# A change to a kernel

A Trainium2 kernel in Tile for eight cores. Each change is traced through the code before it is run; then its result is given, and at the end why.

## The kernel

This version passes the check below.

~~~python
import contextlib
import numpy as np
import ml_dtypes
from concourse import bass, mybir
F32 = mybir.dt.float32
BF16 = mybir.dt.bfloat16
ALU = mybir.AluOpType
ACT = mybir.ActivationFunctionType
GROUPS = [list(range(8))]
CORES = ("core_a", "core_b", "hbm")
EPS = 1e-5
TWO_PI = 2.0 * np.pi
MAGIC = float(1.5 * 2**23)
def input_shard_spec():
    h = (CORES, None)
    return {
        "L0_attn_x": (CORES, None, None),
        "L0_attn_log_A_real": h,
        "L0_attn_A_imag": h,
        "L0_attn_C_re": h,
        "L0_attn_C_im": h,
        "L0_attn_log_dt": (CORES,),
        "L0_attn_D": (CORES,),
    }
def _bf(a):
    return np.ascontiguousarray(a).astype(ml_dtypes.bfloat16)
def _fwd(pos):
    f = np.arange(128)[None, :].astype(np.float64)
    re = np.cos(TWO_PI * f * pos / 256)
    im = -np.sin(TWO_PI * f * pos / 256)
    im[:, 0] = np.cos(np.pi * pos[:, 0])
    return np.concatenate([re, im], axis=1)
def _c0():
    c = np.zeros((128, 84))
    c[:32, 0:32] = np.eye(32)
    c[:, 32:48] = 32.0 * np.arange(16)
    c[:, 48] = 1.0
    c[:, 49:81] = np.arange(32)
    return _bf(c)
def _cdft():
    m = np.arange(128)[:, None].astype(np.float64)
    f = m
    mt = m.T
    g1 = 2 * np.cos(TWO_PI * f * mt / 256) / 256
    g1[0] = 1.0 / 256
    g2 = -g1
    g2[0] = np.cos(np.pi * mt[0]) / 256
    g3 = -2 * np.sin(TWO_PI * f * mt / 256) / 256
    g3[0] = 0
    return _bf(np.concatenate([_fwd(m), g1, g2, g3, np.eye(128)], axis=1))
def _cph():
    b = np.arange(32)[:, None].astype(np.float64)
    c = np.zeros((64, 4, 256))
    for o in range(4):
        c[:32, o] = _fwd(128.0 + 32 * o + b)
        c[32:, o] = _fwd(32.0 * o + b)
    return _bf(c.reshape(64, 1024))
def kernel(tc, ins, outs):
    nc = tc.nc
    V, S, G, T = nc.vector, nc.scalar, nc.gpsimd, nc.tensor
    I = {k.replace("L0_attn_", "a_").replace("L0_ffn_", "f_"): v for k, v in ins.items()}
    out = outs[0]
    c0_d = nc.inline_tensor(_c0(), name="c0t")
    cd_d = nc.inline_tensor(_cdft(), name="cdft")
    cp_d = nc.inline_tensor(_cph(), name="cph")
    with (
        tc.sbuf_pool(name="sb", bufs=1) as sb,
        tc.sbuf_pool(name="wk", bufs=2) as wk,
        tc.psum_pool(name="psA", bufs=3) as psA,
        tc.psum_pool(name="psB", bufs=2) as psB,
        tc.psum_pool(name="psC", bufs=2) as psC,
        tc.psum_pool(name="psY", bufs=1) as psY,
    ):
        def pa(shape, dt=F32, name="pa"):
            return psA.tile(shape, dt, name=name, tag="A")
        def pb(shape, dt=F32, name="pb"):
            return psB.tile(shape, dt, name=name, tag="B")
        def py(shape, dt=F32, name="py"):
            return psY.tile(shape, dt, name=name, tag="Y")
        def pc(shape, dt=F32, name="pc"):
            return psC.tile(shape, dt, name=name, tag="C")
        def st(shape, dt=F32, name="t"):
            return sb.tile(shape, dt, name=name, tag=name)
        prm = [st([32, 64], BF16, f"prm{i}") for i in range(4)]
        c0 = st([128, 84], BF16, "c0")
        ldt = st([128, 16], BF16, "ldt")
        x = st([128, 4, 256], BF16, "x")
        dd = st([64, 32], BF16, "dd")
        cd = st([128, 768], BF16, "cd")
        cp = st([64, 4, 256], BF16, "cp")
        nc.gpsimd.dma_start(
            out=ldt[:], in_=I["a_log_dt"][:].rearrange("(g d) -> g d", g=2).unsqueeze(1).to_broadcast([2, 64, 16])
        )
        nc.sync.dma_start(out=prm[0][:], in_=I["a_log_A_real"][:, :])
        nc.scalar.dma_start(out=c0[:], in_=c0_d[:, :])
        nc.sync.dma_start(out=prm[1][:], in_=I["a_A_imag"][:, :])
        nc.sync.dma_start(out=prm[2][:], in_=I["a_C_re"][:, :])
        nc.sync.dma_start(out=prm[3][:], in_=I["a_C_im"][:, :])
        nc.gpsimd.dma_start(out=x[:], in_=I["a_x"][0].rearrange("(c p) h -> p c h", p=128))
        nc.sync.dma_start(out=cd[:], in_=cd_d[:, :])
        nc.sync.dma_start(out=cp[:], in_=cp_d[:, :].rearrange("p (o f) -> p o f", o=4))
        nc.sync.dma_start(out=dd[32:33, :], in_=I["a_D"][:].unsqueeze(0))
        lnw = st([128, 256], BF16, "lnw")
        lnb = st([128, 256], BF16, "lnb")
        nc.gpsimd.dma_start(out=lnw[:], in_=I["a_ln_w"][:].partition_broadcast(128))
        nc.gpsimd.dma_start(out=lnb[:], in_=I["a_ln_b"][:].partition_broadcast(128))
        bt = st([36, 128], BF16, "bt")
        nc.sync.dma_start(out=bt[0:32, :], in_=I["f_b1"][:, :].rearrange("e (j p) -> (e j) p", p=128))
        nc.sync.dma_start(out=bt[32:34, :], in_=I["f_ln_g"][:].rearrange("(k p) -> k p", p=128))
        nc.sync.dma_start(out=bt[34:36, :], in_=I["f_ln_b"][:].rearrange("(k p) -> k p", p=128))
        b2 = st([8, 256], BF16, "b2")
        nc.sync.dma_start(out=b2[:], in_=I["f_b2"][:, :])
        rw = st([128, 2, 8], BF16, "rw")
        nc.gpsimd.dma_start(out=rw[:], in_=I["f_rW"][:, :].rearrange("(k p) e -> p k e", p=128))
        rb = st([128, 8], BF16, "rb")
        nc.gpsimd.dma_start(out=rb[:], in_=I["f_rb"][:].partition_broadcast(128))
        w1 = st([128, 8, 2, 512], BF16, "w1")
        w2 = st([128, 8, 4, 256], BF16, "w2")
        for e in range(8):
            nc.sync.dma_start(out=w1[:, e], in_=I["f_W1"][e].rearrange("(k p) f -> p k f", p=128))
            nc.sync.dma_start(out=w2[:, e], in_=I["f_W2"][e].rearrange("(j p) h -> p j h", p=128))
        id32 = c0[0:32, 0:32]
        fa = cd[:, 0:256]
        g1, g2, g3, ident = (cd[:, 256 + 128 * i : 384 + 128 * i] for i in range(4))
        halfpi = st([128, 1], name="halfpi")
        V.memset(halfpi[:], TWO_PI / 4)
        mhalf = st([128, 4], name="mhalf")
        V.memset(mhalf[:], -0.5)
        dum = st([128, 4], name="dum")
        order = contextlib.ExitStack()
        ET = mybir.EngineType
        order.enter_context(tc.manual_schedule(engines={ET.DVE, ET.Activation, ET.Pool}))
        S.activation(dum[:, 0:1], halfpi[:], ACT.Exp)
        def stats(src, name, n):
            mv = st([128, n, 2], name=name + "mv")
            for i in range(n):
                s6 = wk.tile([128, 6], F32, name=name + "s6", tag="s6", bufs=8)
                V.bn_stats(s6[:], src(i))
                V.bn_aggr(mv[:, i, :], s6[:])
            return mv
        def rsq(mv, name, n, scale=1.0, eps=EPS):
            r = st([128, n], name=name + "r")
            ve = st([128, n], name=name + "ve")
            V.tensor_scalar(ve[:], mv[:, :, 1], scale, eps, ALU.mult, ALU.add)
            G.tensor_tensor(r[:], ve[:], mhalf[:, 0:n], ALU.pow)
            return r
        pT = pc([128, 4, 16], name="pT")
        pT2 = pc([128, 4, 16], name="pT2")
        for i in range(4):
            for g in range(2):
                T.matmul(
                    (pT if i < 2 else pT2)[64 * g : 64 * g + 64, i, :],
                    lhsT=prm[i][:],
                    rhs=id32[:, 16 * g : 16 * g + 16],
                    start=True,
                    stop=True,
                )
        dt = st([128, 16], name="dt")
        S.activation(dt[:], ldt[:], ACT.Exp)
        ea = st([128, 16], name="ea")
        S.activation(ea[:], pT[:, 0, :], ACT.Exp)
        u = st([128, 16], name="u")
        V.scalar_tensor_tensor(u[:], pT[:, 1, :], 1.0 / TWO_PI, dt[:], ALU.mult, ALU.mult)
        dre = st([128, 16], name="dre")
        V.scalar_tensor_tensor(dre[:], ea[:], -1.0, dt[:], ALU.mult, ALU.mult)
        idx = c0[:, 32:81].unsqueeze(1).to_broadcast([128, 16, 49])
        t = st([128, 16, 49], name="tph")
        V.tensor_tensor(t[:], u[:].unsqueeze(2).to_broadcast([128, 16, 49]), idx, ALU.mult)
        ra = st([128, 16, 49], name="ra")
        G.tensor_tensor(ra[:], dre[:].unsqueeze(2).to_broadcast([128, 16, 49]), idx, ALU.mult)
        E = st([128, 16, 49], name="E")
        S.activation(E[:], ra[:], ACT.Exp)
        S.activation(dum[:, 1:2], E[:, 0, 0:1], ACT.Sin)
        rr = st([128, 16, 49], name="rr")
        V.tensor_scalar(rr[:], t[:], MAGIC, None, ALU.add)
        f = st([128, 16, 49], name="f")
        V.scalar_tensor_tensor(f[:], rr[:], MAGIC, t[:], ALU.subtract, ALU.subtract)
        af = st([128, 16, 49], name="af")
        V.scalar_tensor_tensor(af[:], f[:], -1.0, f[:], ALU.mult, ALU.max)
        cs = st([128, 2, 16, 49], name="cs")
        S.activation(cs[:, 1], f[:], ACT.Sin, scale=-TWO_PI * (1 - 1e-6))
        S.activation(cs[:, 0], af[:], ACT.Sin, bias=halfpi[:], scale=-TWO_PI * (1 - 1e-6))
        S.activation(dum[:, 2:3], cs[:, 0, 0, 0:1], ACT.Gelu)
        c4 = st([128, 3, 16], name="c4")
        V.tensor_copy(c4[:, 0, :], pT[:, 1, :])
        V.tensor_copy(c4[:, 1:3, :], pT2[:, 2:4, :])
        aimc, cr, ci = (c4[:, i, :] for i in range(3))
        a2 = st([128, 2, 16], name="a2")
        G.tensor_tensor(a2[:, 0, :], ea[:], ea[:], ALU.mult)
        G.tensor_tensor(a2[:, 1, :], aimc, aimc, ALU.mult)
        q = st([128, 4, 16], name="q")
        G.tensor_tensor(q[:, 0, :], ci, aimc, ALU.mult)
        G.tensor_tensor(q[:, 1, :], cr, ea[:], ALU.mult)
        G.tensor_tensor(q[:, 2, :], ci, ea[:], ALU.mult)
        G.tensor_tensor(q[:, 3, :], cr, aimc, ALU.mult)
        den = st([128, 16], name="den")
        G.tensor_tensor(den[:], a2[:, 0, :], a2[:, 1, :], ALU.add)
        qq = st([128, 2, 16], name="qq")
        G.tensor_tensor(qq[:, 0, :], q[:, 0, :], q[:, 1, :], ALU.subtract)
        G.tensor_tensor(qq[:, 1, :], q[:, 2, :], q[:, 3, :], ALU.add)
        inv = st([128, 16], name="inv")
        V.reciprocal(inv[:], den[:])
        qr = st([128, 16], name="qr")
        V.scalar_tensor_tensor(qr[:], qq[:, 0, :], 2.0, inv[:], ALU.mult, ALU.mult)
        qi = st([128, 16], name="qi")
        V.scalar_tensor_tensor(qi[:], qq[:, 1, :], -2.0, inv[:], ALU.mult, ALU.mult)
        mv1 = st([128, 4, 2], name="mv1")
        def xstats(cs_):
            for c in cs_:
                s6 = wk.tile([128, 6], F32, name="s6", tag="s6", bufs=8)
                V.bn_stats(s6[:], x[:, c, :])
                V.bn_aggr(mv1[:, c, :], s6[:])
        xstats((0, 1))
        ecs = st([128, 2, 16, 17], name="ecs")
        R = st([128, 2, 16, 2, 32], BF16, "R")
        for c, eng in ((1, V), (0, G)):
            V.tensor_tensor(ecs[:, c], cs[:, c, :, 0:17], E[:, :, 0:17], ALU.mult)
            eng.tensor_tensor(R[:, c, :, 0], cs[:, c, :, 17:49], E[:, :, 17:49], ALU.mult)
            S.copy(R[:, c, :, 1], R[:, c, :, 0])
        nr = ecs[:, 0, :, 16:17].rearrange("p h o -> p (h o)")
        ni = ecs[:, 1, :, 16:17].rearrange("p h o -> p (h o)")
        al = st([128, 4, 16], name="al")
        V.tensor_tensor(al[:, 1, :], ni, qi[:], ALU.mult)
        V.tensor_tensor(al[:, 3, :], ni, qr[:], ALU.mult)
        V.scalar_tensor_tensor(al[:, 0, :], nr, 1.0, qr[:], ALU.subtract, ALU.mult)
        V.scalar_tensor_tensor(al[:, 2, :], nr, 1.0, qi[:], ALU.subtract, ALU.mult)
        ab = st([128, 2, 16], name="ab")
        V.tensor_tensor(ab[:, 0, :], al[:, 0, :], al[:, 1, :], ALU.subtract)
        V.tensor_tensor(ab[:, 1, :], al[:, 2, :], al[:, 3, :], ALU.add)
        m1 = st([128, 2, 16, 16], name="m1")
        m2 = st([128, 2, 16, 16], name="m2")
        for i, m in enumerate((m1, m2)):
            V.tensor_tensor(
                m[:], ecs[:, :, :, 0:16], ab[:, i, :].unsqueeze(1).unsqueeze(3).to_broadcast([128, 2, 16, 16]), ALU.mult
            )
        L = st([128, 2, 16, 16], BF16, "L")
        V.tensor_tensor(L[:, 0], m1[:, 0], m2[:, 1], ALU.subtract)
        V.scalar_tensor_tensor(L[:, 1], m1[:, 1], -1.0, m2[:, 0], ALU.mult, ALU.subtract)
        xstats((2, 3))
        r1 = rsq(mv1, "n1", 4)
        x1 = st([128, 4, 256], BF16, "x1")
        def xnorm(cs_):
            for c in cs_:
                V.tensor_scalar(x1[:, c, :], x[:, c, :], mv1[:, c, 0:1], r1[:, c : c + 1], ALU.subtract, ALU.mult)
        kb = st([64, 16, 32], BF16, "kb")
        G.memset(kb[0:32, 0:4, :], 0.0)
        for g in range(2):
            pk = pc([64, 16, 16], name="pk")
            rows = slice(64 * g, 64 * g + 64)
            for h in range(16):
                for c in range(2):
                    T.matmul(
                        pk[:, h, :],
                        lhsT=R[rows, c, h].rearrange("p g b -> p (g b)"),
                        rhs=L[rows, c, h, :],
                        start=(c == 0),
                        stop=(c == 1),
                    )
            hs = slice(16 * g, 16 * g + 16)
            V.tensor_copy(kb[0:32, 4:16, hs], pk[0:32, :, 0:12].rearrange("p h a -> p a h"))
            S.copy(kb[32:64, :, hs], pk[32:64].rearrange("p h a -> p a h"))
            if g == 0:
                xnorm((0, 1))
        V.scalar_tensor_tensor(kb[32:33, 0, :], dd[32:33, :], 1.0, kb[32:33, 0, :], ALU.add, ALU.add)
        pf = pc([128, 2, 128], name="pf")
        for c in range(2):
            for o in range(4):
                T.matmul(
                    pf[:, c, :],
                    lhsT=cp[:, o, c * 128 : c * 128 + 128],
                    rhs=kb[:, o : o + 13 : 4, :],
                    start=(o == 0),
                    stop=(o == 3),
                )
        xf = st([128, 3, 4, 256], BF16, "xf")
        def spectrum(half):
            hs = slice(2 * half, 2 * half + 2)
            for c in range(2):
                p = pb([128, 2, 256], name="pxf")
                T.matmul(p[:], lhsT=fa[:, c * 128 : c * 128 + 128], rhs=x1[:, hs, :], start=True, stop=True)
                S.copy(xf[:, c, hs, :], p[:])
            G.tensor_copy(xf[:, 2, hs, :], xf[:, 0, hs, :])
        spectrum(0)
        ks = st([128, 2, 128], BF16, "ks")
        V.tensor_copy(ks[:, 0], pf[:, 0])
        S.copy(ks[:, 1], pf[:, 1])
        xnorm((2, 3))
        kall = st([128, 8, 256], BF16, "kall")
        with tc.collective(replica_groups=GROUPS, shared_outs=[kall[:]], sems=1) as cc:
            (recv,) = cc.sems
            inc = cc.remote_dma_broadcast_einops(
                kall[:], ks[:].rearrange("p c n -> p (c n)"), remote_sem=recv, repeat="R p f -> S p R f"
            )
            cc.wait_inc(recv, inc, acquire=[kall[:]])
        spectrum(1)
        pbt = pa([128, 36], name="pbt")
        T.matmul(pbt[:], lhsT=bt[:], rhs=ident[0:36, 0:36], start=True, stop=True)
        cols = st([128, 36], name="cols")
        S.copy(cols[:], pbt[:])
        kv = kall[:].rearrange("p r (c d h) -> p c d r h", c=2, d=4)
        x2 = st([128, 4, 256], F32, "x2")
        acc = st([128, 4, 256], F32, "acc")
        inverse = ((g1, g2), (g3, g3))
        def conv(c0_, n):
            y = py([128, n, 256], name="y")
            last = c0_ + n - 1
            steps = []
            def products(d, w, c, pr, lo, k):
                V.tensor_tensor(
                    pr[:, c].rearrange("p n (r h) -> p n r h", r=8),
                    xf[:, w + c, lo : lo + k, :].rearrange("p n (r h) -> p n r h", r=8),
                    kv[:, c, d].unsqueeze(1).to_broadcast([128, k, 8, 32]),
                    ALU.mult,
                )
            def pair(d, w, pr, lo):
                V.tensor_tensor(
                    pr[:, :, 0].rearrange("p c (r h) -> p c r h", r=8),
                    xf[:, w : w + 2, lo, :].rearrange("p c (r h) -> p c r h", r=8),
                    kv[:, :, d],
                    ALU.mult,
                )
            def invert(d, w, c, pr, k):
                T.matmul(
                    y[:, n - k : n, :],
                    lhsT=inverse[w][c],
                    rhs=pr[:, c],
                    start=(d == 0 and w == 0 and c == 0),
                    stop=(d == last and w == 1 and c == 1),
                    skip_group_check=True,
                )
            def step(d, w, c, box):
                lo = max(c0_ - d, 0)
                k = last - d - lo + 1
                if c == 0:
                    box.append(wk.tile([128, 2, k, 256], BF16, name="pr", tag=f"pr{k}{d >= 2}", bufs=6))
                pr = box[0]
                if k == 1:
                    if c == 0:
                        pair(d, w, pr, lo)
                        invert(d, w, 0, pr, k)
                        invert(d, w, 1, pr, k)
                else:
                    products(d, w, c, pr, lo, k)
                    invert(d, w, c, pr, k)
            for d in range(last + 1):
                k = last - d - max(c0_ - d, 0) + 1
                for w in range(2):
                    box = []
                    for c in range(2 if k > 1 else 1):
                        steps.append(lambda d=d, w=w, c=c, box=box: step(d, w, c, box))
            return y, steps
        pending = []
        def fill(k):
            for _ in range(min(k, len(pending))):
                pending.pop(0)()
        def chain(c0_, n, y, nm):
            mv2 = stats(lambda i: y[:, i, :], nm + "n2", n)
            r2 = rsq(mv2, nm + "n2", n)
            tt = st([128, n, 256], F32, nm + "tt")
            for i in range(n):
                V.scalar_tensor_tensor(tt[:, i, :], y[:, i, :], mv2[:, i, 0:1], lnw[:], ALU.subtract, ALU.mult)
            for i in range(n):
                V.scalar_tensor_tensor(tt[:, i, :], tt[:, i, :], r2[:, i : i + 1], lnb[:], ALU.mult, ALU.add)
            mv3 = stats(lambda i: tt[:, i, :], nm + "n3", n)
            r3 = rsq(mv3, nm + "n3", n)
            fill(2)
            xs = st([128, n, 256], F32, nm + "xs")
            for i in range(n):
                V.scalar_tensor_tensor(xs[:, i, :], tt[:, i, :], r3[:, i : i + 1], x[:, c0_ + i, :], ALU.mult, ALU.add)
            mv4 = stats(lambda i: xs[:, i, :], nm + "n4", n)
            r4b = rsq(mv4, nm + "n4b", n, 1.0 + EPS, EPS * EPS)
            fill(2)
            z0 = st([128, n, 256], BF16, nm + "z0")
            for i in range(n):
                V.tensor_scalar(z0[:, i, :], xs[:, i, :], mv4[:, i, 0:1], r4b[:, i : i + 1], ALU.subtract, ALU.mult)
            zT = st([128, 2, n * 128], BF16, nm + "zT")
            for k in range(2):
                pz = pc([128, n * 128], BF16, name="pz")
                for i in range(n):
                    T.transpose(pz[:, i * 128 : i * 128 + 128], z0[:, i, k * 128 : k * 128 + 128], ident)
                S.activation(zT[:, k, :], pz[:], ACT.Identity, bias=cols[:, 34 + k : 35 + k], scale=cols[:, 32 + k : 33 + k])
            r4 = rsq(mv4, nm + "n4", n)
            fill(3)
            c3 = st([128, n], name=nm + "c3")
            G.tensor_tensor(c3[:], mv3[:, :, 0], r3[:], ALU.mult)
            for i in range(n):
                G.tensor_scalar(
                    acc[:, c0_ + i, :], xs[:, i, :], mv4[:, i, 0:1], r4[:, i : i + 1], ALU.subtract, ALU.mult
                )
                G.tensor_scalar(x2[:, c0_ + i, :], xs[:, i, :], c3[:, i : i + 1], None, ALU.subtract)
            return zT
        def router(c0_, n, zT, nm):
            pl = pc([128, n, 8], name="pl")
            for i in range(n):
                for k in range(2):
                    T.matmul(pl[:, i, :], lhsT=zT[:, k, i * 128 : i * 128 + 128], rhs=rw[:, k, :], start=(k == 0), stop=(k == 1))
            sp = [128, n, 8]
            lg = st(sp, name=nm + "lg")
            V.tensor_tensor(lg[:], pl[:], rb[:].unsqueeze(1).to_broadcast(sp), ALU.add)
            mx = st(sp, name=nm + "mx")
            for i in range(n):
                V.max(mx[:, i, :], lg[:, i, :])
            sh = st(sp, name=nm + "sh")
            V.tensor_tensor(sh[:], lg[:], mx[:, :, 0:1].to_broadcast(sp), ALU.subtract)
            th = st(sp, name=nm + "th")
            S.activation(th[:], sh[:], ACT.Tanh, scale=0.5)
            mk = st(sp, name=nm + "mk")
            V.tensor_tensor(mk[:], lg[:], mx[:, :, 1:2].to_broadcast(sp), ALU.is_ge)
            om = st(sp, name=nm + "om")
            V.tensor_scalar(om[:], th[:], -1.0, 1.0, ALU.mult, ALU.add)
            V.reciprocal(om[:], om[:])
            ex = st(sp, name=nm + "ex")
            V.scalar_tensor_tensor(ex[:], th[:], 1.0, om[:], ALU.add, ALU.mult)
            Z = st([128, n], name=nm + "Z")
            V.reduce_sum(Z[:], ex[:], axis=mybir.AxisListType.X)
            em = st(sp, name=nm + "em")
            V.tensor_tensor(em[:], ex[:], mk[:], ALU.mult)
            s2 = st([128, n], name=nm + "s2")
            V.reduce_sum(s2[:], em[:], axis=mybir.AxisListType.X)
            dn = st([128, n], name=nm + "dn")
            V.scalar_tensor_tensor(dn[:], Z[:], 1e-8, s2[:], ALU.mult, ALU.max)
            V.reciprocal(dn[:], dn[:])
            wt = st(sp, name=nm + "wt")
            V.tensor_tensor(wt[:], em[:], dn[:].unsqueeze(2).to_broadcast(sp), ALU.mult)
            wtb = st(sp, BF16, nm + "wtb")
            V.tensor_copy(wtb[:], wt[:])
            pw = pc([8, n * 128], BF16, name="pw")
            for i in range(n):
                T.transpose(pw[:, i * 128 : i * 128 + 128], wtb[:, i, :], ident)
            wT = st([8, n * 128], BF16, nm + "wT")
            V.tensor_copy(wT[:], pw[:])
            pq = pc([128, n, 256], name="pq")
            for i in range(n):
                T.matmul(pq[:, i, :], lhsT=wT[:, i * 128 : i * 128 + 128], rhs=b2[:], start=True, stop=True)
            hs = slice(c0_, c0_ + n)
            V.tensor_tensor(acc[:, hs, :], acc[:, hs, :], pq[:], ALU.add)
            return wt
        def expert(c0_, n, e, zT, wt):
            hid = wk.tile([128, 4, n * 128], BF16, name="hid", tag=f"hid{n}", bufs=8 if n == 1 else 4)
            for j in range(4):
                ph = pa([128, n * 128], name="ph")
                for k in range(2):
                    T.matmul(ph[:], lhsT=w1[:, e, k, j * 128 : j * 128 + 128], rhs=zT[:, k, :], start=(k == 0), stop=(k == 1))
                S.activation(hid[:, j, :], ph[:], ACT.Gelu, bias=cols[:, e * 4 + j : e * 4 + j + 1])
            po = pb([128, n, 256], name="po")
            for i in range(n):
                for j in range(4):
                    T.matmul(po[:, i, :], lhsT=hid[:, j, i * 128 : i * 128 + 128], rhs=w2[:, e, j, :], start=(j == 0), stop=(j == 3))
            for i in range(n):
                a = acc[:, c0_ + i, :]
                V.scalar_tensor_tensor(a, po[:, i, :], wt[:, i, e : e + 1], a, ALU.mult, ALU.add)
        ov = out[:, :, :].rearrange("b (c p) h -> p b c h", p=128)
        def finish(c0_, n, nm):
            mv5 = stats(lambda i: acc[:, c0_ + i, :], nm + "n5", n)
            r5 = rsq(mv5, nm + "n5", n)
            fin = st([128, n, 256], BF16, nm + "fin")
            for i in range(n):
                a = acc[:, c0_ + i, :]
                V.tensor_scalar(a, a, mv5[:, i, 0:1], None, ALU.subtract)
                V.scalar_tensor_tensor(fin[:, i, :], a, r5[:, i : i + 1], x2[:, c0_ + i, :], ALU.mult, ALU.add)
            every = st([128, 8, n * 256], BF16, nm + "every")
            with tc.collective(replica_groups=GROUPS, shared_outs=[every[:]], sems=1) as cc:
                (recv,) = cc.sems
                inc = cc.remote_dma_broadcast_einops(
                    every[:], fin[:].rearrange("p c h -> p (c h)"), remote_sem=recv, repeat="R p f -> S p R f"
                )
                cc.wait_inc(recv, inc, acquire=[every[:]])
            ev = every[:].rearrange("p b (c h) -> p b c h", c=n)
            for i in range(n):
                for b in (0, 4):
                    nc.sync.dma_start(out=ov[:, b : b + 4, c0_ + i], in_=ev[:, b : b + 4, i])
        pieces = tuple((i, 1, f"p{i}") for i in range(4))
        zts, wts = [None] * 4, [None] * 4
        y, steps = conv(0, 1)
        for f_ in steps:
            f_()
        ynext, pending = conv(1, 1)
        zts[0] = chain(0, 1, y, "p0")
        fill(99)
        order.close()
        wts[0] = router(0, 1, zts[0], "p0")
        zts[1] = chain(1, 1, ynext, "p1")
        wts[1] = router(1, 1, zts[1], "p1")
        for i in range(4):
            for e in range(8):
                expert(i, 1, e, zts[i], wts[i])
                if e == 1 and i < 2:
                    y, pending = conv(i + 2, 1)
                    fill(99)
                    zts[i + 2] = chain(i + 2, 1, y, f"p{i + 2}")
                if e == 3 and i < 2:
                    wts[i + 2] = router(i + 2, 1, zts[i + 2], f"p{i + 2}")
            finish(i, 1, f"p{i}")
~~~

## The check

Each version is built for the chip and then run in the instruction-level simulator with its race detector on. The run must end, and the outputs must be finite and agree with the reference within bounds. A version can fail by a data race, a semaphore race, a deadlock, NaN or inf, wrong values, a read of memory that it has not written, or a refusal by the build. The simulator fills memory that was never written with NaN and refuses most reads of bytes that still belong to an earlier tile. Tile gives a tile its slot at its first write; tiles of one tag take their slots in the order in which the code first writes them, while other ready work may be reordered; a deadlock over slots is found when the kernel is built. The race detector takes semaphore waits and drains, with what follows from them, as order. Queue order serves between TensorE's matmuls and transposes, except in the row-tile case below; on another engine it does not order a compute instruction's write after an earlier compute instruction's read, whatever the distance. It also counts as data races, when nothing orders them, two engines on one PSUM bank and 32-partition quadrant, reads included; two matmuls from different row tiles of one tiling mode into one bank and quadrant; and two Pool instructions in which different Q7 cores both read or both write the same 16 partitions, the cores being counted from each operand's start partition. A wait on an engine's compute instruction covers its earlier compute instructions. Most reads of SBUF or PSUM bytes last written under another tensor's name are refused, padding included.

## Change 1, to the kernel above

~~~diff
--- before.py
+++ after.py
@@ -102,8 +102,8 @@
         nc.sync.dma_start(out=dd[32:33, :], in_=I["a_D"][:].unsqueeze(0))
         lnw = st([128, 256], BF16, "lnw")
         lnb = st([128, 256], BF16, "lnb")
-        nc.gpsimd.dma_start(out=lnw[:], in_=I["a_ln_w"][:].partition_broadcast(128))
-        nc.gpsimd.dma_start(out=lnb[:], in_=I["a_ln_b"][:].partition_broadcast(128))
+        nc.sync.dma_start(out=lnw[:], in_=I["a_ln_w"][:].partition_broadcast(128))
+        nc.sync.dma_start(out=lnb[:], in_=I["a_ln_b"][:].partition_broadcast(128))
         bt = st([36, 128], BF16, "bt")
         nc.sync.dma_start(out=bt[0:32, :], in_=I["f_b1"][:, :].rearrange("e (j p) -> (e j) p", p=128))
         nc.sync.dma_start(out=bt[32:34, :], in_=I["f_ln_g"][:].rearrange("(k p) -> k p", p=128))
@@ -111,9 +111,9 @@
         b2 = st([8, 256], BF16, "b2")
         nc.sync.dma_start(out=b2[:], in_=I["f_b2"][:, :])
         rw = st([128, 2, 8], BF16, "rw")
-        nc.gpsimd.dma_start(out=rw[:], in_=I["f_rW"][:, :].rearrange("(k p) e -> p k e", p=128))
+        nc.sync.dma_start(out=rw[:], in_=I["f_rW"][:, :].rearrange("(k p) e -> p k e", p=128))
         rb = st([128, 8], BF16, "rb")
-        nc.gpsimd.dma_start(out=rb[:], in_=I["f_rb"][:].partition_broadcast(128))
+        nc.sync.dma_start(out=rb[:], in_=I["f_rb"][:].partition_broadcast(128))
         w1 = st([128, 8, 2, 512], BF16, "w1")
         w2 = st([128, 8, 4, 256], BF16, "w2")
         for e in range(8):
@@ -242,6 +242,8 @@
         def xnorm(cs_):
             for c in cs_:
                 V.tensor_scalar(x1[:, c, :], x[:, c, :], mv1[:, c, 0:1], r1[:, c : c + 1], ALU.subtract, ALU.mult)
+        dd1 = st([64, 32], BF16, "dd1")
+        G.tensor_scalar(dd1[32:33, :], dd[32:33, :], 1.0, None, ALU.add)
         kb = st([64, 16, 32], BF16, "kb")
         G.memset(kb[0:32, 0:4, :], 0.0)
         for g in range(2):
@@ -261,17 +263,25 @@
             S.copy(kb[32:64, :, hs], pk[32:64].rearrange("p h a -> p a h"))
             if g == 0:
                 xnorm((0, 1))
-        V.scalar_tensor_tensor(kb[32:33, 0, :], dd[32:33, :], 1.0, kb[32:33, 0, :], ALU.add, ALU.add)
-        pf = pc([128, 2, 128], name="pf")
+        pf = [pc([128, 128], name=f"pf{c}") for c in range(2)]
         for c in range(2):
             for o in range(4):
                 T.matmul(
-                    pf[:, c, :],
+                    pf[c][:],
                     lhsT=cp[:, o, c * 128 : c * 128 + 128],
                     rhs=kb[:, o : o + 13 : 4, :],
                     start=(o == 0),
-                    stop=(o == 3),
-                )
+                    stop=False,
+                    skip_group_check=True,
+                )
+            T.matmul(
+                pf[c][:, 0:32],
+                lhsT=cp[32:33, 0, c * 128 : c * 128 + 128],
+                rhs=dd1[32:33, :],
+                start=False,
+                stop=True,
+                skip_group_check=True,
+            )
         xf = st([128, 3, 4, 256], BF16, "xf")
         def spectrum(half):
             hs = slice(2 * half, 2 * half + 2)
@@ -282,8 +292,8 @@
             G.tensor_copy(xf[:, 2, hs, :], xf[:, 0, hs, :])
         spectrum(0)
         ks = st([128, 2, 128], BF16, "ks")
-        V.tensor_copy(ks[:, 0], pf[:, 0])
-        S.copy(ks[:, 1], pf[:, 1])
+        V.tensor_copy(ks[:, 0], pf[0][:])
+        S.copy(ks[:, 1], pf[1][:])
         xnorm((2, 3))
         kall = st([128, 8, 256], BF16, "kall")
         with tc.collective(replica_groups=GROUPS, shared_outs=[kall[:]], sems=1) as cc:
@@ -400,30 +410,31 @@
             mx = st(sp, name=nm + "mx")
             for i in range(n):
                 V.max(mx[:, i, :], lg[:, i, :])
-            sh = st(sp, name=nm + "sh")
-            V.tensor_tensor(sh[:], lg[:], mx[:, :, 0:1].to_broadcast(sp), ALU.subtract)
-            th = st(sp, name=nm + "th")
-            S.activation(th[:], sh[:], ACT.Tanh, scale=0.5)
-            mk = st(sp, name=nm + "mk")
-            V.tensor_tensor(mk[:], lg[:], mx[:, :, 1:2].to_broadcast(sp), ALU.is_ge)
-            om = st(sp, name=nm + "om")
-            V.tensor_scalar(om[:], th[:], -1.0, 1.0, ALU.mult, ALU.add)
+            nb = st([128, 1], name=nm + "nb")
+            G.tensor_scalar(nb[:], mx[:, 0, 0:1], -0.5, None, ALU.mult)
+            th = st([128, 8], name=nm + "th")
+            S.activation(th[:], lg[:, 0], ACT.Tanh, scale=0.5, bias=nb[:])
+            mk = st([128, 8], name=nm + "mk")
+            G.tensor_scalar(mk[:], lg[:, 0], mx[:, 0, 1:2], None, ALU.is_ge)
+            om = st([128, 8], name=nm + "om")
+            G.tensor_scalar(om[:], th[:], -1.0, 1.0, ALU.mult, ALU.add)
+            ex = st([128, 2, 8], name=nm + "ex")
             V.reciprocal(om[:], om[:])
-            ex = st(sp, name=nm + "ex")
-            V.scalar_tensor_tensor(ex[:], th[:], 1.0, om[:], ALU.add, ALU.mult)
-            Z = st([128, n], name=nm + "Z")
-            V.reduce_sum(Z[:], ex[:], axis=mybir.AxisListType.X)
-            em = st(sp, name=nm + "em")
-            V.tensor_tensor(em[:], ex[:], mk[:], ALU.mult)
-            s2 = st([128, n], name=nm + "s2")
-            V.reduce_sum(s2[:], em[:], axis=mybir.AxisListType.X)
-            dn = st([128, n], name=nm + "dn")
-            V.scalar_tensor_tensor(dn[:], Z[:], 1e-8, s2[:], ALU.mult, ALU.max)
+            V.scalar_tensor_tensor(ex[:, 0], th[:], 1.0, om[:], ALU.add, ALU.mult)
+            G.tensor_tensor(ex[:, 1], ex[:, 0], mk[:], ALU.mult)
+            s4 = st([128, 2, 4], name=nm + "s4")
+            G.tensor_tensor(s4[:], ex[:, :, 0:4], ex[:, :, 4:8], ALU.add)
+            s2 = st([128, 2, 2], name=nm + "s2")
+            G.tensor_tensor(s2[:], s4[:, :, 0:2], s4[:, :, 2:4], ALU.add)
+            s1 = st([128, 2], name=nm + "s1")
+            G.tensor_tensor(s1[:], s2[:, :, 0], s2[:, :, 1], ALU.add)
+            dn = st([128, 1], name=nm + "dn")
+            G.tensor_scalar(dn[:], s1[:, 0:1], 1e-8, s1[:, 1:2], ALU.mult, ALU.max)
+            wt = st(sp, name=nm + "wt")
             V.reciprocal(dn[:], dn[:])
-            wt = st(sp, name=nm + "wt")
-            V.tensor_tensor(wt[:], em[:], dn[:].unsqueeze(2).to_broadcast(sp), ALU.mult)
+            G.tensor_scalar(wt[:, 0], ex[:, 1], dn[:], None, ALU.mult)
             wtb = st(sp, BF16, nm + "wtb")
-            V.tensor_copy(wtb[:], wt[:])
+            G.tensor_copy(wtb[:], wt[:])
             pw = pc([8, n * 128], BF16, name="pw")
             for i in range(n):
                 T.transpose(pw[:, i * 128 : i * 128 + 128], wtb[:, i, :], ident)
~~~

### Trace

1. The hunks in order.
   - Four loads (`lnw`, `lnb`, `rw`, `rb`) move from the `gpsimd` queue to `sync`; the destinations are unchanged.
   - New SBUF tile `dd1` [64,32] BF16; one Pool op writes `dd1[32:33, :]` from `dd[32:33, :]`.
   - The VectorE add into `kb[32:33, 0, :]` goes. `pf` becomes two tag-C tiles of [128,128] F32, and each gains a ninth-operand matmul with K=1 at partition 32 into columns 0:32.
   - The `ks` copies read `pf[0]` and `pf[1]`.
   - The router is rewritten for n=1, mostly on Pool, with new tiles `nb`, `s4`, `s1` and reshaped `th`, `mk`, `om`, `ex`, `s2`, `dn`.

2. The loads. Can `sync` carry them? The Trainium skill's DMA page ties casting to the GpSimd path. The dtypes of these inputs are not printed. Other parameters of the same modules, such as `f_ln_g`, `f_b2` and `a_D`, already load through `sync` into BF16 tiles, and `out` takes BF16 from `sync`, so the printed evidence favours BF16 inputs. `rw` is 256 runs of 16 bytes, far under the descriptor limit. The partition broadcast repeats only a source, which is allowed. A small doubt about dtype remains.

3. The K=1 matmul, numerically. `lhsT=cp[32:33, 0, ...]` is row b=0 of `_fwd(32*o+b)` with o=0, that is position 0. The removed add went to `kb[32, 0, :]`, multiplied by this same row. `kb[:, 0:13:4, :]` takes a = 0, 4, 8, 12, so a=0 fills columns 0:32. The new output `pf[c][:, 0:32]` matches. `dd1` holds D+1 rounded to BF16, and the old sum was rounded to BF16 too, so the error is of the same size.

4. Written bits. For o=0, `start=True` covers all 128 columns of `pf[c]` in four quadrants. The next three add, and the last has `start=False` on columns whose bits are set, so it adds. Columns 32:128 never see a `stop`; the skill's PSUM page states that `last_mm` has no observable effect, and `skip_group_check=True` is on every matmul of the group. Both lhsT and rhs start at partition 32, a legal row-tile position.

5. Do the row tiles race in one bank? The four DFT matmuls have K=64 from partition 0, a 64-row tile. The K=1 matmul is a 32-row tile at row 32. The check names different row tiles of one tiling mode; these are two modes, and the 64-row tile covers rows 32 to 63. The earlier 32-row users of the bank, the `prm` matmuls into `pT`, are separated by reads of `pT`, the phase work and the `pk` copies, all semaphore-ordered. The `pk` of g=1 uses the 64-row tile at row 64 in slot 1, where `pf[1]` follows; `pf` waits for `kb`, which waits for the copies out of that `pk`. This suspicion ends with those waits.

6. Tag C has two slots. First writes run `pT`(0), `pT2`(1), `pk`(0), `pk`(1), `pf[0]`(0), `pf[1]`(1), then `pz`. Each `pk` is released by its VectorE and ScalarE copies, which stand earlier in both manual queues. `pf[0]` is released by `V.tensor_copy(ks[:, 0], ...)` and `pf[1]` by `S.copy(ks[:, 1], ...)`, both before `chain`. No cycle appears. The two copies now read two banks, so they do not collide.

7. The router. `nb` = -0.5·max1 enters Tanh as a bias, giving tanh(0.5·(lg-max1)), as before. th ≤ 0, so 1-th lies in [1,2] and the reciprocal is finite. `ex[:, 0]` = (1+th)/(1-th); `ex[:, 1]` is masked by lg ≥ max2. The tree halves 8 to 4 to 2 to 1, so `s1` = [Z, masked sum], and `dn` = max(Z·1e-8, masked sum), reciprocated. All operands are SBUF and written under their own names first: `lg` by VectorE from PSUM, `mx` by `V.max`. Pool never touches PSUM here. Every Pool operand starts at partition 0 across 128, so core k always serves the same 16 partitions, and no two Pool cores meet in this chain.

8. The new Pool op `G.tensor_scalar(dd1[32:33, :], dd[32:33, :], 1.0, None, ALU.add)`. Is `dd[32]` written first? Yes, by the `a_D` load, and Tile waits for it. The matmul reads only `dd1[32:33]`. Placement on the engine: this region is under `manual_schedule` with Pool in the set, so Pool order is as written. The Pool instruction before it is `r1`'s `G.tensor_tensor(r[:], ve[:], mhalf[:, 0:n], ALU.pow)`, on partitions 0 to 127; the one after is `G.memset(kb[0:32, 0:4, :], 0.0)`.

9. Which cores serve them? The check counts cores from each operand's start partition. In the pow, partitions 32 to 47 belong to core 2. In the `dd1` op the operand starts at 32, so core 0 reads `dd` and writes `dd1` in partitions 32 to 47. Thus core 2 and core 0 both read, and both write, the same 16 partitions in neighbouring Pool instructions. The check counts this pairing as a data race, reads included, so distinct tensors do not obviously excuse it.

10. Does anything order the two? The `dd1` op depends on the `dd` DMA alone; that DMA does not wait on Pool. The pow waits on VectorE's `ve` and raises its semaphore for `xnorm`, which the `dd1` op does not wait for. The skill's GPSIMD page states that consecutive Pool instructions are not a barrier between Q7 cores and, where one reads partitions that a different core wrote, asks for a wait on the producer's completion between them. So nothing printed orders them. The `kb` memset uses cores 0 and 1 on partitions 0 to 31 and does not meet partition 32. The old version had no Pool operand starting off partition 0, since the add was on VectorE.

11. The later Pool op, `G.tensor_copy(xf[:, 2, hs, :], ...)`, meets the `dd1` op as well. Its order goes through the ScalarE copy and the spectrum matmul; whether that comes after the `pf` matmuls depends on TensorE's scheduling. The pow pair is the firmer case.

12. Weighing. The numbers, PSUM groups, slots and router close. The dtype of the moved loads is a lesser open point. The strongest finding is the off-zero Pool operand beside the pow, unordered on the fixed Pool sequence; the remaining doubt is whether the check requires a shared tensor. The forecast is a data race between two Pool instructions.

Verdict before the run: it fails with a data race (chance of passing: 40 in 100).

### Result

The version passed the check.

## Why change 1 passed

A near version was refused by the build:

~~~text
AssertionError: tensor_tensor on nc.gpsimd: divide with in0 dt.float32, in1 dt.float32 and out dt.float32 has no Pool-engine datapath: with a floating-point out the Pool engine runs only pow, or add, subtract and mult on floating-point inputs (neuron-cc: NCC_IBIR766 "the Pool engine only supports pow/add/subtract/mult for float TensorTensor", or NCC_IXCG966 / NCC_IXCG083 when in0 is a 32- or 64-bit integer); use nc.vector.tensor_tensor
~~~

From that version to this one:

~~~diff
--- before.py
+++ after.py
@@ -419,8 +419,7 @@
             om = st([128, 8], name=nm + "om")
             G.tensor_scalar(om[:], th[:], -1.0, 1.0, ALU.mult, ALU.add)
-            op = st([128, 8], name=nm + "op")
-            G.tensor_scalar(op[:], th[:], 1.0, None, ALU.add)
             ex = st([128, 2, 8], name=nm + "ex")
-            G.tensor_tensor(ex[:, 0], op[:], om[:], ALU.divide)
+            V.reciprocal(om[:], om[:])
+            V.scalar_tensor_tensor(ex[:, 0], th[:], 1.0, om[:], ALU.add, ALU.mult)
             G.tensor_tensor(ex[:, 1], ex[:, 0], mk[:], ALU.mult)
             s4 = st([128, 2, 4], name=nm + "s4")
@@ -432,8 +431,7 @@
             dn = st([128, 1], name=nm + "dn")
             G.tensor_scalar(dn[:], s1[:, 0:1], 1e-8, s1[:, 1:2], ALU.mult, ALU.max)
-            iv = st([128, 1], name=nm + "iv")
-            G.tensor_tensor(iv[:], mhalf[:, 0:1], dn[:], ALU.divide)
             wt = st(sp, name=nm + "wt")
-            G.tensor_scalar(wt[:, 0], ex[:, 1], iv[:], -2.0, ALU.mult, ALU.mult)
+            V.reciprocal(dn[:], dn[:])
+            G.tensor_scalar(wt[:, 0], ex[:, 1], dn[:], None, ALU.mult)
             wtb = st(sp, BF16, nm + "wtb")
             G.tensor_copy(wtb[:], wt[:])
~~~

The version builds because the router's two quotients are no longer asked of Pool. The near version had `G.tensor_tensor(ex[:, 0], op[:], om[:], ALU.divide)` and `G.tensor_tensor(iv[:], mhalf[:, 0:1], dn[:], ALU.divide)`. The message, not a skill page, gives the deciding rule: with a float output, Pool's tensor_tensor runs only pow, add, subtract and mult. Both divides match its three float32 dtypes; it does not say which, likely the `ex` one, written first. Here `V.reciprocal(om[:], om[:])` and `V.reciprocal(dn[:], dn[:])` take over, and Pool's remaining tensor_tensor calls in the router are add and mult. The values stay finite: 1-th lies in [1, 2], and the masked sum contains ex = 1.

The K=1 matmul also holds: `cp[32:33, 0, ...]` is position 0, `pf[c][:, 0:32]` is a=0, and its bits are set by the o=0 matmul.

The other delicate place is `dd1[32:33, :]` on Pool beside the `r1` pow. The run reported no race there. No explicit wait is printed; the protection may be a wait that Tile generates, but the result does not show the mechanism.

On a chip. No chip run of this version is shown, and a pass in the simulator leaves that open.

The trace in hindsight. Step 10 stopped short. Its line "So nothing printed orders them." is true of the printed lines, but it looked only for data dependences in them, although Tile generates semaphore waits in this kernel that are not printed, and it assumed without checking that none is generated for a Pool instruction whose cores are counted from another start partition. Step 9's count itself stands: partitions 32 to 47 fall to core 2 in the pow and to core 0 in the `dd1` op. The run shows only that the pair is not reported. Step 12 then ranked this unproved gap above everything that had closed, and its forecast of a data race between two Pool instructions was false.

Step 7 checked memory, partitions and finiteness but not whether each ALU operation is legal on Pool, which is the point the near version failed on. For tensor_tensor the printed lines show the answer: both reciprocals are `V.`, and each `G.tensor_tensor` in the router is add or mult. The `G.tensor_scalar` calls, with `ALU.is_ge` and `ALU.max` among them, lie outside that message; only the pass shows that the build takes them.

Step 1's "ninth-operand matmul" is also false: each `pf[c]` has four matmuls, and the new one is its fifth.

To carry over. When elementwise work moves from VectorE to Pool, check each call's ALU operation against what Pool runs for that instruction and dtype. Where an operand starts off partition 0, count the cores, but do not take the absence of an explicit wait in a Tile kernel as proof that no wait is generated.
